# A change to a kernel

A Trainium2 kernel in raw Bass. Each change is traced through the code before it is run; then its result is given, and at the end why.

## The inputs

From the reference program:

~~~python
kernel_name = 'mk_gnn_ffn_d1_gnn_r8_03ea4a'
~~~

The reference program's inputs, by name, type and shape:

~~~text
x: float32 [1250, 1024]
src: int32 [20000]
dst: int32 [20000]
L0_gnn_W: float32 [1024, 1024]
L0_gnn_b: float32 [1024]
L0_ffn_router_w: float32 [8, 1024]
L0_ffn_router_b: float32 [8]
L0_ffn_w1: float32 [8, 512, 1024]
L0_ffn_b1: float32 [8, 512]
L0_ffn_w2: float32 [8, 1024, 512]
L0_ffn_b2: float32 [8, 1024]
L0_ffn_ln_w: float32 [1024]
L0_ffn_ln_b: float32 [1024]
~~~

## The kernel

This version passes the check below. Parts that the changes do not touch are left out, as marked.

~~~python
from contextlib import ExitStack
import concourse.bass as bass
from concourse import mybir
from concourse.alu_op_type import AluOpType as ALU
F32 = mybir.dt.float32
F16 = mybir.dt.float16
F8 = mybir.dt.float8e4
I32 = mybir.dt.int32
U32 = mybir.dt.uint32
ACT = mybir.ActivationFunctionType
AXX = mybir.AxisListType.X
ds = bass.ds
P = 128
N = 1250
NT = -(-N // P)
NP = NT * P
D = 1024
DK = D // P
HALF = 512
E = 20000
EP = P
ET = -(-E // EP)
BIG = 1000.0
NE = 8
FF = 512
FK = FF // P
PIECES = 8
STAGES = 4
NW = 4 * NT
WD = P // 4
WK = NT * WD
MAIN = 5
RING = 16
EXTRA = 2
ETP = ET + MAIN + EXTRA
NSTEP = -(-(ET - MAIN) // EXTRA)
SPLIT = 4096
WORD = 20
NWORD = NW // WORD
OHW = P + WK
COUNT_GROUPS = (0, 1, 2, 3), (4, 5, 6, 7), (8, 9)
NG = len(COUNT_GROUPS)
PART_1, PART_2 = (0, 1), (2,)
STEP_BLOCKS = (0, 1), (2, 3), (4,), (5,), (6,), (7,), (8,), (9,)
NORM_GROUPS = (0,), (1,), (2, 3, 4, 5), (6, 7, 8, 9)
QUARTERS = 4
AGAIN = 4
WSCALE = 256.0
EPS1 = 1e-5
EPS2 = 1e-12
CT = 3
CH = CT * P
CPE = -(-N // CH)
CAP = CPE * CH
NROW = NP + CH
MAXC = NE + 2 * N // CH + 2
EXACT16 = 2048
RANGE_CONSTS, PE_CONSTS, EDGE_CONSTS, ALL_CONSTS = 4, 7, 8, 15
LAST_GROUPS = (0, 1, 2, 3), (4, 5, 6, 7), (8, 9)
ACT_TILES = (0, 1), (4, 5), (8,)
ADDED = LAST_GROUPS[0]
WHOLE = LAST_GROUPS[1] + LAST_GROUPS[2]
BASE = 336
CPT = CAP // P
BIG_STEPS = (EXACT16 // EP - 1 - MAIN) // EXTRA + 1
assert NWORD * WORD == NW and (MAIN + (BIG_STEPS - 1) * EXTRA) * EP < EXACT16
assert CPE & (CPE - 1) == 0
FIRST = 0, 1
FIRST_CH = len(FIRST) * P
FIRST_TILES = 7
PLAN = 32
EARLY = 4
W2AT = DK * FF
WB = 2 * PIECES * D
LO = PIECES * D
class Steps:
    def __init__(self, eng, sem):
        self.eng, self.sem, self.base, self.k = eng, sem, 0, 0
    def enter(self, base):
        self.base, self.k = base, 0
    def did(self, ins):
        self.k += 1
        ins.then_inc(self.sem, 1)
    def wait(self):
        self.eng.wait_ge(self.sem, self.base + self.k)
    def link(self, ins):
        self.did(ins)
        self.wait()
def build(nc, x, src, dst, dst_rows, wst, b, router_w, router_b, b1, b2, ln_w, ln_b,
          x2_rows, cw_rows, acc_rows, slot_table, out):
    ctx = ExitStack()
    with ctx:
        def sb(name, shape, dt):
            return ctx.enter_context(nc.sbuf_tensor(name, shape, dt))
        def sem(name):
            return ctx.enter_context(nc.semaphore(name))
# ... lines 97 to 102 left out
        zeros16 = early[:, at:at + P // 2].bitcast(F16)
# ... lines 104 to 114 left out
        ones16 = sb("ones16", [P, P], F16)
# ... lines 116 to 134 left out
        ct_hi = counts[:, 0:NT * NP // 2].bitcast(F16)
        ct_lo = counts[:, NT * NP // 2:].bitcast(F8)
        at = 0
        step_from = counts[:, at:at + NSTEP]
# ... lines 139 to 148 left out
        at += 2 * NW
        bias_row = counts[0:1, 2 * NP:2 * NP + D]
        span_row = counts[:, at:at + 4 * NW]
        steps_f = span_row[:, 3 * NW:4 * NW]
# ... lines 153 to 159 left out
        words_f = counts[:, at:at + NWORD + 1]
        assert at + NWORD + 1 <= NP
        def strip_cols(w):
            at = NT * NP // 2 + w // 4 * (NP // 4) + w % 4 * 2 * MAIN
            return counts[:, at:at + 2 * MAIN]
        work = sb("work", [P, CT * D], F32)
# ... lines 166 to 180 left out
        deg_s = sb("deg_s", [P, NT], F32)
        deg_f = sb("deg_f", [P, NT], F32)
        q_dis = sb("q_dis", [P, NT], F32)
        dis = sb("dis", [P, NT], F32)
# ... lines 185 to 247 left out
        y_lo = counts[:, at:at + FK * CH // 2].bitcast(F16)
        assert at + FK * CH // 2 <= NT * NP * 3 // 4
        y_out = [work[:, i * D:(i + 1) * D] for i in range(CT)]
        b2_row = [wbuf1[:, 2 * PIECES * D + i * 2 * D:2 * PIECES * D + (i + 1) * 2 * D].bitcast(F32) for i in range(2)]
        fin = [wbuf0[:, r * 2 * D:(r + 1) * 2 * D].bitcast(F32) if r < PIECES
               else stage[:, (r - PIECES) * D:(r - PIECES + 1) * D] for r in range(NT)]
        stats5 = oh_all[:, 0:NT * 12].rearrange("p (r s) -> p r s", s=12)
        mv5 = cw2[:, 0:2 * NT].rearrange("p (r s) -> p r s", s=2)
        sum5, minus5, square5 = [cw[:, i * NT:(i + 1) * NT] for i in range(3)]
        var5, std5, rstd5, q5 = [cw2[:, (2 + i) * NT:(3 + i) * NT] for i in range(4)]
        e_hi = [w[:, 0:PIECES * D] for w in (wbuf0, wbuf1)]
        e_lo = [w[:, PIECES * D:2 * PIECES * D] for w in (wbuf0, wbuf1)]
        onehots = wbuf1[:, 0:(RING + EXTRA) * OHW]
        at = (RING + EXTRA) * OHW
        raw_counts = [wbuf1[:, at + i * 2 * NP:at + (i + 1) * 2 * NP].bitcast(F32) for i in range(2)]
        XT_AT = 2 * (NT - 2) * D
        at += 4 * NP
        raw16 = [wbuf1[:, at + i * NP:at + (i + 1) * NP] for i in range(2)]
        assert at + 2 * NP <= XT_AT
        xt = wbuf1[:, XT_AT:]
        w_hi, w_lo = e_hi[0], e_lo[0]
        hs = wbuf1
        ps = ctx.enter_context(nc.psum_tensor("ps", [P, 8 * HALF], F32))
        def bank(i, n=1):
            return ps[:, i * HALF:(i + n) * HALF]
        count_ps = [bank(0), bank(1)]
        raw_ps = [bank(2)[:, 0:WK], bank(7)[:, 0:WK]]
        xt_ps = bank(3, 2)
        lin_ps = bank(5, 2)
        misc_ps = bank(7)
        deg_lo_ps = misc_ps[:, WK:WK + NT]
        agg_ps = [bank(0, 2), bank(2, 2)]
        x2t_ps = bank(4, 2)
        router_ps = bank(6)
        rank_ps = bank(7)
        up_ps = [ps[:, c * HALF:c * HALF + CH] for c in range(FK)]
        x4_ps = [ps[:, (4 + i) * HALF:(4 + i) * HALF + CH] for i in range(2)]
        down_ps = [bank(6), bank(7)]
        act_step5 = sem("act_step5")
        agg_done = sem("agg_done")
        b_in = sem("b_in")
        bias_hi_done = sem("bias_hi_done")
        bias_in = sem("bias_in")
        bias_lo_done = sem("bias_lo_done")
        blank = sem("blank")
        chunks_done = sem("chunks_done")
        consts_done = sem("consts_done")
        consts_in = sem("consts_in")
        count_done = sem("count_done")
        count_hi_read = sem("count_hi_read")
        cols_done = sem("cols_done")
        deg_lo_added = sem("deg_lo_added")
        deg_lo_done = sem("deg_lo_done")
        lo_read = sem("lo_read")
        lo_turned = sem("lo_turned")
        raw32_done = sem("raw32_done")
        raw_lo_done = sem("raw_lo_done")
        cw_copied = sem("cw_copied")
        cw_done = sem("cw_done")
        cw_in = sem("cw_in")
        cw_stored = sem("cw_stored")
        deg_hi_done = sem("deg_hi_done")
        deg_sqrt = sem("deg_sqrt")
        deg_summed = sem("deg_summed")
        dis_done = sem("dis_done")
        down_done = sem("down_done")
        down_read = sem("down_read")
        dst_rows_in = sem("dst_rows_in")
        dve_step = sem("dve_step")
        dve_step3 = sem("dve_step3")
        dve_step4 = sem("dve_step4")
        dve_step5 = sem("dve_step5")
        e_lo_done = sem("e_lo_done")
        edges_in = sem("edges_in")
        finished = sem("finished")
        first_done = sem("first_done")
        first_hi_done = sem("first_hi_done")
        first_lo_done = sem("first_lo_done")
        gap_done = sem("gap_done")
        gap_exp = sem("gap_exp")
        gelu_done = sem("gelu_done")
        hs_hi_done = sem("hs_hi_done")
        hs_lo_done = sem("hs_lo_done")
        ids_in = sem("ids_in")
        last_adds = sem("last_adds")
        lin_done = sem("lin_done")
        lin_read = sem("lin_read")
        lnb_in = sem("lnb_in")
        mask_done = sem("mask_done")
# ... lines 337 to 406 left out
        def settle(eng):
            eng.sem_inc(carrier, 1)
        def stored(eng, r):
            eng.wait_ge(x2_first_stored, 16 * min(r, FIRST_TILES))
            eng.wait_ge(x2_stored, 16 * r + 16 * max(r - FIRST_TILES, 0))
        def words_of(eng):
            at = 2 * NW
            words = [eng.value_load(ranges[0:1, at + h:at + h + 1], min_val=0, max_val=2 ** WORD - 1) for h in range(NWORD)]
            return words, eng.value_load(ranges[0:1, at + NWORD:at + NWORD + 1], min_val=0, max_val=1)
        def extra_steps(eng, w):
            first = eng.value_load(ranges[0:1, w:w + 1], min_val=0, max_val=ET - 1)
            steps = eng.value_load(ranges[0:1, NW + w:NW + w + 1], min_val=0, max_val=SPLIT ** 2 - 1)
            return first, steps // SPLIT, steps % SPLIT
        block = ctx.enter_context(nc.Block())
        @block.gpsimd
        def _(pool):
# ... lines 423 to 433 left out
            g.affine_select(out=tri, in_=tri, compare_op=ALU.is_gt, fill=0.0, base=0,
                            pattern=[[1, NW]], channel_multiplier=-1).then_inc(consts_done, 1)
            g.iota(iota16, [[1, WK]], base=0, channel_multiplier=0,
                   allow_small_or_imprecise_dtypes=True).then_inc(consts_done, 1)
            pool.wait_ge(blank, 5)
            g.affine_select(out=ident16[:], in_=ident16[:], compare_op=ALU.not_equal, fill=1.0, base=0,
                            pattern=[[-1, P]], channel_multiplier=1).then_inc(consts_done, 1)
            g.affine_select(out=tri16[:], in_=tri16[:], compare_op=ALU.is_gt, fill=0.0, base=0,
                            pattern=[[1, P]], channel_multiplier=-1).then_inc(consts_done, 1)
            for c in (g.memset(ones16[:], 1.0),
                      g.iota(expert_no[:], [[1, NE]], base=0, channel_multiplier=0, allow_small_or_imprecise_dtypes=True),
                      g.iota(first_slot[:], [[CAP, NE]], base=0, channel_multiplier=0,
# ... lines 446 to 451 left out
            def columns(m):
                for w in range(4 * m, 4 * m + 4):
                    first = pool.value_load(ranges[0:1, w:w + 1], min_val=0, max_val=ET - 1)
                    g.tensor_copy(strip_cols(w).rearrange("p (h k) -> p h k", h=2),
                                  edge_cols[:].rearrange("p (h k) -> p h k", h=2)[:, :, ds(first, MAIN)]
                                  ).then_inc(cols_done, 1)
# ... lines 458 to 460 left out
            def split_lo(q, hi, lo):
                s = q % STAGES
                cs = slice(q % PIECES * D, (q % PIECES + 1) * D)
                pool.wait_ge(w_hi_done, q + 1)
                g.tensor_tensor(lo[:, cs], stage[:, s * D:(s + 1) * D], hi[:, cs], ALU.subtract).then_inc(w_lo_done, 1)
            def xs_lo(m):
                pool.wait_ge(xs_hi_done, m + 1)
                g.tensor_tensor(xs[:, D:], xn, xs[:, 0:D], ALU.subtract).then_inc(xs_done, 1)
            def add_lnb(r):
                rs = slice(r * D, (r + 1) * D)
                pool.wait_ge(xn_done, NT + r + 1)
                g.tensor_tensor(t[:, rs], t[:, rs], b_row[:], ALU.add).then_inc(x1b_done, 1)
            def gather_first(i, ids, tiles):
                g.indirect_dma_start(out=gx0[i], out_offset=None, in_=x2_rows[0:CH + tiles * P, :],
                                     in_offset=bass.IndirectOffsetOnAxis(ap=ids[:, i:i + 1].bitcast(U32), axis=0)
                                     ).then_inc(gathered[i], 16)
# ... lines 477 to 499 left out
            def gather_weights(ids):
                for i in range(CT):
                    g.indirect_dma_start(out=cw_next[:, i * NE:(i + 1) * NE], out_offset=None, in_=cw_rows,
                                         in_offset=bass.IndirectOffsetOnAxis(ap=ids[:, i:i + 1].bitcast(U32), axis=0)
                                         ).then_inc(cw_in, 16)
            def gather(rows):
                for i in range(CT):
                    g.indirect_dma_start(out=rows[i], out_offset=None, in_=x2_rows,
                                         in_offset=bass.IndirectOffsetOnAxis(ap=ids[:, i:i + 1].bitcast(U32), axis=0)
                                         ).then_inc(gathered[i], 16)
            def chunk_ids(c, into):
                no = pool.value_load(chunk_at[0:1, ds(c, 1)], min_val=0, max_val=NE * CPE - 1)
                st4.did(g.tensor_copy(into[:], slot_ids[:, ds(no * CT, CT)]))
                st4.wait()
                settle(pool)
# ... lines 515 to 587 left out
            def piece(q, splits):
                if splits:
                    sp.wait_ge(w_lo_done, q - STAGES + 1)
                s = q % STAGES
                sp.dma_start(stage[:, s * D:(s + 1) * D], wst[q // PIECES, q % PIECES]).then_inc(stage_in[s], 16)
# ... lines 593 to 664 left out
        def _(act):
            a = nc.scalar
            scaled_of = Steps(act, w_scaled)
            def split_hi(q, hi):
                s, j = q % STAGES, q % PIECES
                piece = stage[:, s * D:(s + 1) * D]
                act.wait_ge(stage_in[s], (q // STAGES) * 16 + 16)
                scaled_of.link(a.activation(piece, piece, ACT.Copy, scale=WSCALE))
                a.activation(hi[:, j * D:(j + 1) * D], piece, ACT.Copy).then_inc(w_hi_done, 1)
            def sqrt_var(r):
                act.wait_ge(var_done, len(NORM_GROUPS) + r + 1)
                a.activation(std[:, 1:2], std[:, 0:1], ACT.Sqrt).then_inc(std_done, 1)
            def weight_hi(q):
                act.wait_ge(stage_in[q % STAGES], (q // STAGES) * 16 + 16)
                a.activation(w_hi[:, q * D:(q + 1) * D], stage[:, q % STAGES * D:(q % STAGES + 1) * D], ACT.Copy,
                             scale=WSCALE).then_inc(w_hi_done, 1)
            def norm_std(n):
                cs = slice(NORM_GROUPS[n][0], NORM_GROUPS[n][-1] + 1)
                act.wait_ge(var_done, n + 1)
                a.activation(std5[:, cs], var5[:, cs], ACT.Sqrt).then_inc(std_done, 1)
            def xs_hi(m):
                act.wait_ge(xn_done, m + 1)
                if m:
                    act.wait_ge(xt_done, m)
                a.activation(xs[:, 0:D], xn, ACT.Copy).then_inc(xs_hi_done, 1)
            def raw_out(w):
                m, j = w // 4, w % 4
                raw32, hi = [r[m % 2].rearrange("p (h d) -> p h d", d=P)[:, :, j * WD:(j + 1) * WD]
                             for r in (raw_counts, raw16)]
                strip = raw_ps[w % 2].rearrange("p (h d) -> p h d", d=WD)
                act.wait_ge(raw_done, w + 1)
                with act.If(big):
                    if m >= 2:
                        act.wait_ge(raw_lo_done, m - 1)
                    a.activation(raw32, strip, ACT.Copy).then_inc(raw32_done, 1)
                a.activation(hi, strip, ACT.Copy).then_inc(raw_read, 1)
            def count_hi(m, groups):
                for g in groups:
                    his = COUNT_GROUPS[g]
                    q, at = NG * m + g, m * NP + his[0] * P
                    act.wait_ge(count_done, q + 1)
                    a.activation(ct_hi[:, at:at + len(his) * P], count_ps[q % 2][:, 0:len(his) * P], ACT.Copy
                                 ).then_inc(count_hi_read, 1)
            def xt_hi(m):
                act.wait_ge(xt_done, m + 1)
                a.activation(xt[:, m % 2 * 2 * D:m % 2 * 2 * D + D], xt_ps, ACT.Copy).then_inc(xt_hi_done, 1)
            def h_out(m, lin_ps=lin_ps):
                act.wait_ge(lin_done, m + 1)
                a.activation(t[:, m * D:(m + 1) * D], lin_ps, ACT.Copy, scale=1.0 / WSCALE).then_inc(lin_read, 1)
# ... lines 714 to 764 left out
            h_out(NT - 2)
            act.wait_ge(deg_summed, 1)
            a.activation(deg_s[:], deg_f[:], ACT.Sqrt).then_inc(deg_sqrt, 1)
            act.wait_ge(spare_in, 1 + 16 * 3 * CT)
            act.wait_ge(dis_done, 1)
            def hs_hi(m):
                a.activation(hs[:, ds(m * 2 * D, D)], t[:, ds(m * D, D)], ACT.Copy,
                             scale=dis[:, ds(m, 1)]).then_inc(hs_hi_done, 1)
# ... lines 773 to 793 left out
            def first_turned(j):
                act.wait_ge(first_done, j + 1)
                a.activation(x4[:, j * 2 * CH:j * 2 * CH + FIRST_CH], x4_ps[j % 2][:, 0:FIRST_CH], ACT.Copy
                             ).then_inc(first_hi_done, 1)
# ... lines 798 to 805 left out
            def turned(c, j, at=0):
                act.wait_ge(x4_done, c * DK + (j + 1))
                a.activation(x4[:, j * 2 * CH + at:(2 * j + 1) * CH], x4_ps[j % 2][:, at:], ACT.Copy
                             ).then_inc(x4_hi_done, 1)
            def piece_hi(e, j, split):
                s = j % STAGES
                act.wait_ge(stage_in[s], (e + 2) * (16 * PIECES // STAGES) + 16 * (j // STAGES + 1))
                a.activation(split[:, j * D:(j + 1) * D], stage[:, s * D:(s + 1) * D], ACT.Copy,
                             scale=WSCALE).then_inc(w_hi_done, 1)
# ... lines 815 to 838 left out
            def next_bias(e, h, c0):
                act.wait_ge(y_ready_b2, c0 + 1)
                act.dma_start(b2_row[1 - h], b2[ds(e + 1, 1), :].rearrange("o d -> (o d)").partition_broadcast(P)
                              ).then_inc(b2_in[1 - h], 16)
# ... lines 843 to 873 left out
            def sums_of(n):
                for r in ACT_TILES[n]:
                    act.wait_ge(fin_in[r], 16)
                    st5.link(a.activation(junk[0], fin[r], ACT.Copy, accum_out=sum5[:, r:r + 1]))
                    st5.link(a.activation(minus5[:, r:r + 1], sum5[:, r:r + 1], ACT.Copy, scale=-1.0 / D))
                    st5.did(a.activation(junk[1], fin[r], ACT.Square, bias=minus5[:, r:r + 1],
                                         accum_out=square5[:, r:r + 1]))
                st5.wait()
                cs = slice(ACT_TILES[n][0], ACT_TILES[n][-1] + 1)
                a.activation(square5[:, cs], square5[:, cs], ACT.Copy, scale=1.0 / D).then_inc(square5_done, 1)
# ... lines 884 to 897 left out
        def _(dve):
            v = nc.vector
            step = Steps(dve, dve_step)
            def newton(r, x, q, steps):
                steps.link(v.tensor_tensor(q, r, x, ALU.mult))
                steps.link(v.tensor_tensor(q, q, r, ALU.mult))
                steps.link(v.tensor_scalar(q, q, -0.5, 1.5, ALU.mult, ALU.add))
                return v.tensor_tensor(r, r, q, ALU.mult)
            def carry_wait(col):
                v.tensor_copy(hold[:, 0:1], col)
            def layernorm_stats(xm, eps, steps):
                steps.did(v.bn_stats(stats[:, 0:6], xm[0]))
                steps.did(v.bn_stats(stats[:, 6:12], xm[1]))
                steps.wait()
                carry_wait(stats[:, 0:1])
                steps.link(v.bn_aggr(mv[:], stats[:]))
                return v.tensor_scalar(std[:, 0:1], mv[:, 1:2], eps, None, ALU.add)
            def norm_stats(n):
                for r in NORM_GROUPS[n]:
                    for h in range(2):
                        step.did(v.bn_stats(stats5[:, r, 6 * h:6 * h + 6], t[:, r * D + h * HALF:r * D + (h + 1) * HALF]))
                step.wait()
                for r in NORM_GROUPS[n]:
                    step.did(v.bn_aggr(mv5[:, r, :], stats5[:, r, :]))
                step.wait()
                cs = slice(NORM_GROUPS[n][0], NORM_GROUPS[n][-1] + 1)
                v.tensor_scalar(var5[:, cs], mv5[:, cs, 1], EPS1, None, ALU.add).then_inc(var_done, 1)
            def norm_rstd(n):
                cs = slice(NORM_GROUPS[n][0], NORM_GROUPS[n][-1] + 1)
                dve.wait_ge(std_done, n + 1)
                step.link(v.reciprocal(rstd5[:, cs], std5[:, cs]))
                step.link(newton(rstd5[:, cs], var5[:, cs], q5[:, cs], step))
            def xn_of(m):
                v.tensor_scalar(xn, t[:, m * D:(m + 1) * D], mv5[:, m, 0:1], rstd5[:, m:m + 1],
                                ALU.subtract, ALU.mult).then_inc(xn_done, 1)
            def xs_lo(m):
                dve.wait_ge(xs_hi_done, m + 1)
                v.scalar_tensor_tensor(xs[:, D:], xn, 1.0, xs[:, 0:D], ALU.mult, ALU.subtract).then_inc(xs_done, 1)
            def weight_lo(q):
                s, cs = q % STAGES, slice(q * D, (q + 1) * D)
                dve.wait_ge(w_hi_done, q + 1)
                v.scalar_tensor_tensor(w_lo[:, cs], stage[:, s * D:(s + 1) * D], WSCALE, w_hi[:, cs],
                                       ALU.mult, ALU.subtract).then_inc(w_lo_done, 1)
            v.memset(ident[:], 0.0).then_inc(blank, 1)
            v.memset(tri, 1.0).then_inc(blank, 1)
            v.memset(ident16[:], 0.0).then_inc(blank, 1)
            v.memset(zeros16[:], 0.0).then_inc(blank, 1)
            v.memset(tri16[:], 1.0).then_inc(blank, 1)
            step.did(v.memset(pow2[0:1, 0:1], 1.0))
# ... lines 947 to 978 left out
            step.wait()
            v.engine_nop().then_inc(spans_cols, 1)
            dve.wait_ge(x0_in, 16)
            norm_stats(0)
            dve.wait_ge(spans_tr, 1)
            step.did(v.tensor_reduce(span[0:NW, 0:1], misc_ps[0:NW, 0:2 * P], AXX, ALU.max))
            step.link(v.tensor_reduce(span[0:NW, 1:2], misc_ps[0:NW, 2 * P:4 * P], AXX, ALU.max))
            step.link(v.tensor_scalar(span[0:NW, 2:3], span[0:NW, 0:1], -1.0, BIG, ALU.mult, ALU.add))
            step.did(v.tensor_scalar(span[0:NW, 3:4], span[0:NW, 2:3], ET - 1.0, None, ALU.min))
# ... lines 988 to 1005 left out
            dve.wait_ge(spans_ps, 1)
            step.link(v.tensor_copy(span_row[0:1, 0:3 * NW], misc_ps[0:1, 0:3 * NW]))
            step.did(v.tensor_copy(ranges[0:1, 0:NW], span_row[0:1, 2 * NW:3 * NW]))
            step.did(v.scalar_tensor_tensor(steps_f[0:1, :], span_row[0:1, 0:NW], SPLIT + 1.0, span_row[0:1, NW:2 * NW],
# ... lines 1010 to 1023 left out
            def onehot_pair(w, src_col, key_col, slot):
                at = slot * OHW
                v.tensor_scalar(onehots[:, at:at + P], iota16[:, 0:P], src_col, None, ALU.is_equal)
                return v.tensor_scalar(onehots[:, at + P:at + OHW], iota16, float(w * WK), key_col,
                                       ALU.add, ALU.is_equal)
            extras, big = words_of(dve)
            def window_onehots(w):
                cols = strip_cols(w)
                dve.wait_ge(cols_done, w + 1)
                for u in range(MAIN):
# ... lines 1034 to 1036 left out
                    onehot_pair(w, cols[:, u:u + 1], cols[:, MAIN + u:MAIN + u + 1], n % RING).then_inc(onehot_done, 1)
                with dve.If(extras[w // WORD] // 2 ** (w % WORD) % 2):
                    first, s0, s1 = extra_steps(dve, w)
                    with dve.Fori(s0, s1) as i:
                        k = dve.snap(first + MAIN + (i - s0) * EXTRA).with_bounds(min_val=0, max_val=ETP - EXTRA)
                        for u in range(EXTRA):
                            dve.wait_ge(extra_used, i * EXTRA + (u + 1))
                            onehot_pair(w, src_lo[:, ds(k + u, 1)], key[:, ds(k + u, 1)], RING + u).then_inc(extra_done, 1)
            def count_lo(m):
                with dve.If(big):
                    dve.wait_ge(spare_in, 1)
                    dve.wait_ge(raw_read, 4 * m + 4)
                    dve.wait_ge(raw32_done, 4 * m + 4)
                    v.tensor_tensor(raw_lo, raw_counts[m % 2], raw16[m % 2], ALU.subtract).then_inc(raw_lo_done, 1)
                    for g, his in enumerate(COUNT_GROUPS):
                        n, cs = len(his) * P, slice(m * NP + his[0] * P, m * NP + (his[-1] + 1) * P)
                        dve.wait_ge(lo_turned, NG * m + g + 1)
                        v.tensor_tensor(ct_lo[:, cs], count_ps[0][:, 0:n], zero_row[:, 0:n],
                                        ALU.subtract, saturate=False).then_inc(lo_read, 1)
            def xt_lo(m):
                at = m % 2 * 2 * D
                dve.wait_ge(xt_hi_done, m + 1)
                v.tensor_tensor(xt[:, at + D:at + 2 * D], xt_ps, xt[:, at:at + D], ALU.subtract).then_inc(xt_lo_done, 1)
# ... lines 1060 to 1084 left out
                    xn_of(m + 1)
                    norms += 1
                else:
                    xn_of(m + 1)
                    window_onehots(windows[1])
                if not m:
                    weight_lo(5)
                xs_lo(m + 1)
                if not m:
                    weight_lo(6)
                    weight_lo(7)
                window_onehots(windows[2])
                if m:
                    count_lo(blocks[0] - 1)
                window_onehots(windows[3])
                if len(blocks) == 2:
                    window_onehots(windows[4])
                    window_onehots(windows[5])
                xt_lo(m + 1)
                if len(blocks) == 2:
                    window_onehots(windows[6])
                    count_lo(blocks[0])
                    window_onehots(windows[7])
            xn_of(NT - 1)
            xs_lo(NT - 1)
            count_lo(NT - 1)
            xt_lo(NT - 1)
            dve.wait_ge(deg_hi_done, 1)
            step.link(v.tensor_copy(deg_f[:], misc_ps[:, 0:NT]))
            with dve.If(big):
                dve.wait_ge(deg_lo_done, 1)
                v.tensor_tensor(deg_f[:], deg_f[:], deg_lo_ps, ALU.add).then_inc(deg_lo_added, 1)
                dve.wait_ge(deg_lo_added, 1)
            v.engine_nop().then_inc(deg_summed, 1)
            dve.wait_ge(deg_sqrt, 1)
            step.link(v.reciprocal(dis[:], deg_s[:]))
            newton(dis[:], deg_f[:], q_dis[:], step).then_inc(dis_done, 1)
            dve.wait_ge(dis_done, 1)
            def hs_lo(m):
                dve.wait_ge(hs_hi_done, m + 1)
                v.scalar_tensor_tensor(hs[:, ds(m * 2 * D + D, D)], t[:, ds(m * D, D)], dis[:, ds(m, 1)],
                                       hs[:, ds(m * 2 * D, D)], ALU.mult, ALU.subtract).then_inc(hs_lo_done, 1)
            for m in range(NT):
                hs_lo(m)
            st3 = Steps(dve, dve_step3)
            dve.wait_ge(consts_in, 16 * 5)
            dve.wait_ge(rw_hi_done, 1)
            v.scalar_tensor_tensor(rw_lo[:], rw[:], WSCALE, rw_hi[:], ALU.mult, ALU.subtract).then_inc(rw_lo_done, 1)
            st3.link(v.tensor_scalar(first_slot[:], first_slot[:], float(P), None, ALU.mult))
            st3.link(v.tensor_copy(carry[:], first_slot[:]))
            def x2t_lo(r):
                dve.wait_ge(x2t_hi_done, r + 1)
                v.tensor_tensor(x2t[:, D:], x2t_ps, x2t[:, 0:D], ALU.subtract).then_inc(x2t_lo_done, 1)
            def add_agg(r):
                dve.wait_ge(x_again0, 16)
                if r >= AGAIN:
                    dve.wait_ge(x_again1, 16)
                for n in range(2):
                    cs = slice(r * D + n * HALF, r * D + (n + 1) * HALF)
                    dve.wait_ge(agg_done, 2 * r + n + 1)
                    st3.did(v.scalar_tensor_tensor(t[:, cs], agg_ps[r % 2][:, n * HALF:(n + 1) * HALF], dis[:, r:r + 1],
# ... lines 1146 to 1197 left out
            def first_turned(j):
                dve.wait_ge(first_hi_done, j + 1)
                v.tensor_tensor(x4[:, (2 * j + 1) * CH:(2 * j + 1) * CH + FIRST_CH], x4_ps[j % 2][:, 0:FIRST_CH],
                                x4[:, j * 2 * CH:j * 2 * CH + FIRST_CH], ALU.subtract).then_inc(first_lo_done, 1)
            for r in range(NT + 2):
# ... lines 1203 to 1210 left out
                if r == NT + 1:
                    st3.wait()
                    v.engine_nop().then_inc(gap_done, 1)
                if 2 <= r:
                    place(r - 2)
# ... lines 1216 to 1262 left out
            def turned(c, j, at=0):
                dve.wait_ge(x4_hi_done, c * DK + (j + 1))
                v.tensor_tensor(x4[:, (2 * j + 1) * CH + at:(j + 1) * 2 * CH], x4_ps[j % 2][:, at:],
                                x4[:, j * 2 * CH + at:(2 * j + 1) * CH], ALU.subtract).then_inc(x4_lo_done, 1)
            def weights_of(c):
                dve.wait_ge(cw_in, c * (16 * CT) + 16 * CT)
                v.tensor_copy(cw_chunk[:], cw_next[:]).then_inc(cw_copied, 1)
            def piece_lo(e, j, split):
                hi, lo = split
                s = j % STAGES
                dve.wait_ge(w_hi_done, e * PIECES + (2 * PIECES + j + 1))
                v.scalar_tensor_tensor(lo[:, j * D:(j + 1) * D], stage[:, s * D:(s + 1) * D], WSCALE,
                                       hi[:, j * D:(j + 1) * D], ALU.mult, ALU.subtract).then_inc(e_lo_done, 1)
# ... lines 1276 to 1329 left out
            def expert(e, h, pair, split):
# ... lines 1331 to 1333 left out
                if isinstance(e, int) and e == NE - 1:
                    settle(dve)
                    c_last = dve.value_load(last_chunk[:], min_val=NE - 1, max_val=MAXC - 3)
                    with dve.If(c_last > c0):
                        with dve.Fori(c0, c_last) as c:
                            chunk(c, e, h, None)
                    chunk(c_last, e, h, None, last=True)
                else:
                    chunk(c0, e, h, split)
                    with dve.If(c1 > c0 + 1):
                        with dve.Fori(c0 + 1, c1) as c:
                            chunk(c, e, h, None)
            dve.wait_ge(b2_in[0], 16)
# ... lines 1347 to 1353 left out
            v.tensor_copy(needs[:], needs_f[:]).then_inc(needs_done, 1)
            with dve.If(more_first):
                with dve.Fori(1, end_first) as c:
                    chunk(c, 0, 0, None)
            expert(1, 1, 0, (e_hi[0], e_lo[0]))
            with dve.Fori(1, NE // 2 - 1) as pair:
                for h in range(2):
                    expert(pair * 2 + h, h, pair, (e_hi[1 - h], e_lo[1 - h]))
# ... lines 1362 to 1364 left out
            def weigh(r):
                by_act = any(r in pair for pair in ACT_TILES)
                mean, centre = (minus5[:, r:r + 1], ALU.add) if by_act else (mv5[:, r, 0:1], ALU.subtract)
                v.scalar_tensor_tensor(fin[r], fin[r], mean, lnw_row[:], centre, ALU.mult).then_inc(weighed, 1)
            for n, tiles in enumerate(LAST_GROUPS):
                own = tiles
                if n < len(ACT_TILES):
                    own = tiles[len(ACT_TILES[n]):]
                cs = slice(own[0], own[-1] + 1)
                for r in own:
                    dve.wait_ge(fin_in[r], 16)
# ... lines 1376 to 1382 left out
                if n < len(ACT_TILES):
                    st5.did(ins)
                    cs = slice(tiles[0], own[0])
                    dve.wait_ge(square5_done, n + 1)
                    ins = v.tensor_scalar(var5[:, cs], square5[:, cs], EPS2, None, ALU.add)
                    st5.wait()
                ins.then_inc(var5_done, 1)
                cs = slice(tiles[0], tiles[-1] + 1)
                for r in tiles[:-1]:
                    weigh(r)
# ... lines 1393 to 1405 left out
        def _(pe):
# ... lines 1407 to 1409 left out
            for i, vv in enumerate((first_v, last_v)):
                for h in range(2):
                    ins = nc.tensor.transpose(misc_ps[:, (2 * i + h) * P:(2 * i + h + 1) * P], vv[:, h, :], ident[:])
            ins.then_inc(spans_tr, 1)
            pe.wait_ge(spans_n, 1)
            mm(misc_ps[0:1, 0:NW], span[0:NW, 5:6], tri[0:NW, :], start=True, stop=True)
            mm(misc_ps[0:1, NW:2 * NW], span[0:NW, 5:6], ident[0:NW, 0:NW], start=True, stop=True)
            mm(misc_ps[0:1, 2 * NW:3 * NW], span[0:NW, 3:4], ident[0:NW, 0:NW], start=True,
               stop=True).then_inc(spans_ps, 1)
            def transposed(out, rows):
                for j in range(DK):
                    for h in range(2):
                        ins = mm(out[:, j * P:(j + 1) * P], rows[:, h * D + j * P:h * D + (j + 1) * P], ident16[:],
                                 start=(h == 0), stop=(h == 1), skip_group_check=True)
                return ins
            def turn(m):
                pe.wait_ge(xs_done, m + 1)
                if m:
                    pe.wait_ge(xt_lo_done, m)
                transposed(xt_ps, xs).then_inc(xt_done, 1)
            def count_window(w):
# ... lines 1431 to 1434 left out
                for u in range(MAIN):
# ... lines 1436 to 1438 left out
                    mm(o, onehots[:, at:at + P], onehots[:, at + P:at + OHW], start=(u == 0), stop=False,
                       skip_group_check=True).then_inc(onehot_used, 1)
                with pe.If(extras[w // WORD] // 2 ** (w % WORD) % 2):
                    _, s0, s1 = extra_steps(pe, w)
                    with pe.Fori(s0, s1) as i:
                        for u in range(EXTRA):
                            at = (RING + u) * OHW
                            pe.wait_ge(extra_done, i * EXTRA + (u + 1))
                            mm(o, onehots[:, at:at + P], onehots[:, at + P:at + OHW], start=False, stop=False,
                               skip_group_check=True).then_inc(extra_used, 1)
                mm(o[:, m * WD:(m + 1) * WD], ident16[:], ident16[:, j * WD:(j + 1) * WD], start=False, stop=False,
                   skip_group_check=True)
                mm(o[:, 0:1], zeros16, zeros16[:, 0:1], start=False, stop=True, skip_group_check=True).then_inc(raw_done, 1)
            def count_turn(m, groups):
                pe.wait_ge(raw_read, 4 * m + 4)
                for g in groups:
                    his, q = COUNT_GROUPS[g], NG * m + g
                    if q >= 2:
                        pe.wait_ge(count_hi_read, q - 1)
                    for i, hi in enumerate(his):
                        ins = mm(count_ps[q % 2][:, i * P:(i + 1) * P], raw16[m % 2][:, hi * P:(hi + 1) * P], ident16[:],
                                 start=True, stop=True)
                    ins.then_inc(count_done, 1)
            def count_turn_lo(m):
                with pe.If(big):
                    pe.wait_ge(raw_lo_done, m + 1)
                    pe.wait_ge(count_hi_read, NG * (m + 1))
                    for g, his in enumerate(COUNT_GROUPS):
                        if m + g:
                            pe.wait_ge(lo_read, NG * m + g)
                        for i, hi in enumerate(his):
                            ins = mm(count_ps[0][:, i * P:(i + 1) * P], raw_lo[:, hi * P:(hi + 1) * P], ident16[:],
                                     start=True, stop=True)
                        ins.then_inc(lo_turned, 1)
                    pe.wait_ge(lo_read, NG * (m + 1))
                    for r in range(NT):
                        cs = slice(m * NP + r * P, m * NP + (r + 1) * P)
                        ins = mm(deg_lo_ps[:, r:r + 1], ct_lo[:, cs], ones16[:, 0:1], start=(m == 0), stop=(m == NT - 1),
                                 skip_group_check=True)
                    if m == NT - 1:
                        ins.then_inc(deg_lo_done, 1)
            def linear(m, quarter, out=lin_ps):
                if quarter == 0:
                    pe.wait_ge(xt_lo_done, m + 1)
                    if m and out is lin_ps:
                        pe.wait_ge(lin_read, m)
                per = 2 * DK // QUARTERS
                for part in range(quarter * per, (quarter + 1) * per):
                    n, k = part // DK, part % DK
                    if m == 0 and n == 0:
                        pe.wait_ge(w_lo_done, k + 1)
                    at = m % 2 * 2 * D + k * P
                    x_hi, x_lo = xt[:, at:at + P], xt[:, at + D:at + D + P]
                    ws = slice(k * D + n * HALF, k * D + (n + 1) * HALF)
                    o = out[:, n * HALF:(n + 1) * HALF]
                    mm(o, x_hi, w_hi[:, ws], start=(k == 0), stop=False)
                    mm(o, x_hi, w_lo[:, ws], start=False, stop=False)
                    mm(o, x_lo, w_hi[:, ws], start=False, stop=False)
                    if k == DK - 1:
                        if m == 0 and n == 0:
                            pe.wait_ge(bias_in, 16)
                        ins = mm(o, ones16[0:2, :], bias2[0:2, n * HALF:(n + 1) * HALF], start=False, stop=True)
                if quarter == QUARTERS - 1:
                    ins.then_inc(lin_done, 1)
            pe.wait_ge(ranges_done, 1)
            pe.wait_ge(consts_done, ALL_CONSTS)
            turn(0)
            extras, big = words_of(pe)
            for m, blocks in enumerate(STEP_BLOCKS):
                windows = [4 * k + j for k in blocks for j in range(4)]
# ... lines 1509 to 1514 left out
                count_window(windows[2])
                if m:
                    count_turn(blocks[0] - 1, PART_2)
                    count_turn_lo(blocks[0] - 1)
                turn(m + 1)
                if len(blocks) == 2:
                    count_window(windows[3])
                linear(m, 2)
                if len(blocks) == 2:
                    count_window(windows[4])
                    count_window(windows[5])
                    count_turn(blocks[0], PART_1)
                    count_window(windows[6])
                    count_turn(blocks[0], PART_2)
                    count_turn_lo(blocks[0])
                count_window(windows[-1])
                linear(m, 3)
            linear(NT - 2, 0)
            count_turn(NT - 1, PART_1)
            linear(NT - 2, 1)
            count_turn(NT - 1, PART_2)
            count_turn_lo(NT - 1)
            turn(NT - 1)
            pe.wait_ge(count_hi_read, NG * NT)
            for r in range(NT):
                for m in range(NT):
                    cs = slice(m * NP + r * P, m * NP + (r + 1) * P)
                    ins = mm(misc_ps[:, r:r + 1], ct_hi[:, cs], ones16[:, 0:1], start=(m == 0), stop=(m == NT - 1),
                             skip_group_check=True)
            ins.then_inc(deg_hi_done, 1)
            linear(NT - 2, 2)
            linear(NT - 2, 3)
            for quarter in range(QUARTERS):
                linear(NT - 1, quarter, xt_ps)
            def aggregate(r, n):
                o = agg_ps[r % 2][:, n * HALF:(n + 1) * HALF]
                if r >= 2:
                    pe.wait_ge(var_done, len(NORM_GROUPS) + r - 1)
                for m in range(NT):
                    cs = slice(m * NP + r * P, m * NP + (r + 1) * P)
                    at = m * 2 * D + n * HALF
                    if r == 0:
                        pe.wait_ge(hs_lo_done, m + 1)
                    mm(o, ct_hi[:, cs], hs[:, at:at + HALF], start=(m == 0), stop=False, skip_group_check=True)
                    mm(o, ct_hi[:, cs], hs[:, D + at:D + at + HALF], start=False, stop=False, skip_group_check=True)
                with pe.If(big):
                    for m in range(NT):
                        cs = slice(m * NP + r * P, m * NP + (r + 1) * P)
                        at = m * 2 * D + n * HALF
                        mm(o, ct_lo[:, cs], hs[:, at:at + HALF], start=False, stop=False, skip_group_check=True)
                mm(o[:, 0:P], zeros16[:], zeros16[:], start=False, stop=True, skip_group_check=True).then_inc(agg_done, 1)
            def turn2(r):
                pe.wait_ge(xs_done, NT + r + 1)
                pe.wait_ge(x2t_lo_done, r)
                transposed(x2t_ps, xs).then_inc(x2t_done, 1)
            def route(r):
                pe.wait_ge(x2t_lo_done, r + 1)
                pe.wait_ge(mask_done, r)
                if r == 0:
                    pe.wait_ge(rw_lo_done, 1)
                o = router_ps[:, 0:NE]
                for k in range(DK):
                    hi, lo, ws = slice(k * P, (k + 1) * P), slice(D + k * P, D + (k + 1) * P), slice(k * NE, (k + 1) * NE)
                    mm(o, x2t[:, hi], rw_hi[:, ws], start=(k == 0), stop=False)
                    mm(o, x2t[:, hi], rw_lo[:, ws], start=False, stop=False)
                    ins = mm(o, x2t[:, lo], rw_hi[:, ws], start=False, stop=(k == DK - 1))
                ins.then_inc(router_done, 1)
            def rank(r):
                pe.wait_ge(mask_done, r + 1)
                pe.wait_ge(slots_done, r)
                mm(rank_ps[:, 0:NE], tri16[:], mask[:], start=True, stop=True)
                ins = mm(rank_ps[:, NE:2 * NE], ones16[:], mask[:], start=True, stop=True)
                if r == NT - 1:
                    v = N - r * P
                    ins = mm(rank_ps[:, 2 * NE:3 * NE], ones16[0:v, :], mask[0:v, :], start=True, stop=True)
                ins.then_inc(rank_done, 1)
            def turn_first(j, tiles):
                for i in tiles:
                    if j == 0:
                        pe.wait_ge(gathered[i], 16)
                    for h in range(2):
                        ins = mm(x4_ps[j % 2][:, i * P:(i + 1) * P],
                                 gx0[i].bitcast(F16)[:, h * D + j * P:h * D + (j + 1) * P],
                                 ident16[:], start=(h == 0), stop=(h == 1), skip_group_check=True)
                return ins
            pe.wait_ge(count_hi_read, NG * NT)
# ... lines 1601 to 1615 left out
            def turn4(c, j):
                pe.wait_ge(x4_lo_done, c * DK + (j + 1))
                for i in range(CT):
                    if j == 0:
                        pe.wait_ge(gathered[i], c * 16 + 16)
                    for h in range(2):
                        at = c % 2 * (2 * CT * D) + ((2 * i + h) * D + j * P)
                        ins = mm(x4_ps[j % 2][:, i * P:(i + 1) * P], rows16[:, ds(at, P)], ident16[:],
                                 start=(h == 0), stop=(h == 1), skip_group_check=True)
                ins.then_inc(x4_done, 1)
            def up(c, w, wide=CH, first=0):
# ... lines 1627 to 1642 left out
            def up_rest(c, w):
                pe.wait_ge(x4_lo_done, c * DK + (DK + 2))
                def step(j):
                    for f in range(FK):
                        ws, ws_lo = [ds(w + j * FF + (at + f * P), P) for at in (0, LO)]
                        x_hi, x_lo = [x4[:, ds(j * (2 * CH) + at, CH - BASE)] for at in (BASE, CH + BASE)]
                        o = up_ps[f][:, BASE:CH]
                        first = isinstance(j, int)
                        mm(o, wbufs[:, ws], x_hi, start=first, stop=False, skip_group_check=True)
                        mm(o, wbufs[:, ws], x_lo, start=False, stop=False, skip_group_check=True)
                        mm(o, wbufs[:, ws_lo], x_hi, start=False, stop=not first, skip_group_check=True)
                step(0)
                with pe.Fori(1, DK) as j:
                    step(j)
            def down(c, w, last=False):
# ... lines 1658 to 1660 left out
                for i in range(CT):
                    for n in range(2):
                        k = 2 * i + n
                        pe.wait_ge(down_read, c * (2 * CT) + (k + 1))
                        for f in range(FK):
                            if k == 0:
                                pe.wait_ge(y_lo_done, c * FK + (f + 1))
                            ys = slice(f * CH + i * P, f * CH + (i + 1) * P)
                            ws, ws_lo = [wbufs[:, ds(w + (at + W2AT + f * D + n * HALF), HALF)] for at in (0, LO)]
                            mm(down_ps[n], y_hi[:, ys], ws, start=(f == 0), stop=False)
# ... lines 1671 to 1675 left out
            def half_of(c):
                return pe.value_load(chunk_at[0:1, ds(c, 1)], min_val=0, max_val=NE * CPE - 1) // CPE % 2 * WB
            def weights_ready(table, c):
                need = pe.value_load(table[0:1, ds(c, 1)], min_val=FK, max_val=NE * PIECES)
                pe.wait_ge(e_lo_done, need)
                settle(pe)
            pe.wait_ge(w_lo_done, 2 * PIECES)
            for j in range(DK):
                pe.wait_ge(first_lo_done, j + 1)
                for f in range(FK):
                    ws = slice(j * FF + f * P, j * FF + (f + 1) * P)
                    x_hi, x_lo = [x4[:, at:at + FIRST_CH] for at in (2 * j * CH, (2 * j + 1) * CH)]
                    o = up_ps[f][:, 0:FIRST_CH]
# ... lines 1689 to 1714 left out
def kernel(x, src, dst, L0_gnn_W, L0_gnn_b, L0_ffn_router_w, L0_ffn_router_b, L0_ffn_w1, L0_ffn_b1, L0_ffn_w2,
# ... lines 1716 to 1723 left out
    def edge_tiles(a, behind):
        rows = np.full((ET * EP,), behind, a.dtype)
        rows[:E] = a
        return rows.reshape(ET, EP)
# ... lines 1728 to 1748 left out
    args = {k: nc.dram_tensor(k + "_in", a.shape, mybir.dt.from_np(a.dtype), kind="ExternalInput").ap()
            for k, a in arrays.items()}
    y = nc.dram_tensor("out_dram", (NP, D), F32, kind="ExternalOutput").ap()
    scratch = {
        "x2_rows": nc.dram_tensor("x2_rows", (NROW, D), F32).ap(),
        "cw_rows": nc.dram_tensor("cw_rows", (NROW, NE), F32).ap(),
        "acc_rows": nc.dram_tensor("acc_rows", (NROW, D), F32).ap(),
        "slot_table": nc.dram_tensor("slot_table", (NE * CAP, 1), I32).ap(),
# ... lines 1757 to 1761 left out
~~~

## The check

Each version is built for the chip and then run in the instruction-level simulator with its race detector on. The run must end, and the outputs must be finite and agree with the reference within bounds. A version can fail by a data race, a semaphore race, a deadlock, NaN or inf, wrong values, a read of memory that it has not written, or a refusal by the build. The simulator fills memory that was never written with NaN and refuses most reads of bytes that still belong to an earlier tile.

## Change 1, to the kernel above

~~~diff
--- before.py
+++ after.py
@@ -275,7 +275,7 @@
         xt_ps = bank(3, 2)
         lin_ps = bank(5, 2)
         misc_ps = bank(7)
-        deg_lo_ps = misc_ps[:, WK:WK + NT]
+        deg_lo_ps = misc_ps[:, 48:48 + NT]
         agg_ps = [bank(0, 2), bank(2, 2)]
         x2t_ps = bank(4, 2)
         router_ps = bank(6)
@@ -296,8 +296,6 @@
         count_done = sem("count_done")
         count_hi_read = sem("count_hi_read")
         cols_done = sem("cols_done")
-        deg_lo_added = sem("deg_lo_added")
-        deg_lo_done = sem("deg_lo_done")
         lo_read = sem("lo_read")
         lo_turned = sem("lo_turned")
         raw32_done = sem("raw32_done")
@@ -306,6 +304,7 @@
         cw_done = sem("cw_done")
         cw_in = sem("cw_in")
         cw_stored = sem("cw_stored")
+        deg_done = sem("deg_done")
         deg_hi_done = sem("deg_hi_done")
         deg_sqrt = sem("deg_sqrt")
         deg_summed = sem("deg_summed")
@@ -1111,11 +1110,8 @@
             xt_lo(NT - 1)
             dve.wait_ge(deg_hi_done, 1)
             step.link(v.tensor_copy(deg_f[:], misc_ps[:, 0:NT]))
-            with dve.If(big):
-                dve.wait_ge(deg_lo_done, 1)
-                v.tensor_tensor(deg_f[:], deg_f[:], deg_lo_ps, ALU.add).then_inc(deg_lo_added, 1)
-                dve.wait_ge(deg_lo_added, 1)
-            v.engine_nop().then_inc(deg_summed, 1)
+            dve.wait_ge(deg_done, 1)
+            v.tensor_tensor(deg_f[:], deg_f[:], deg_lo_ps, ALU.add).then_inc(deg_summed, 1)
             dve.wait_ge(deg_sqrt, 1)
             step.link(v.reciprocal(dis[:], deg_s[:]))
             newton(dis[:], deg_f[:], q_dis[:], step).then_inc(dis_done, 1)
@@ -1471,12 +1467,6 @@
                                      start=True, stop=True)
                         ins.then_inc(lo_turned, 1)
                     pe.wait_ge(lo_read, NG * (m + 1))
-                    for r in range(NT):
-                        cs = slice(m * NP + r * P, m * NP + (r + 1) * P)
-                        ins = mm(deg_lo_ps[:, r:r + 1], ct_lo[:, cs], ones16[:, 0:1], start=(m == 0), stop=(m == NT - 1),
-                                 skip_group_check=True)
-                    if m == NT - 1:
-                        ins.then_inc(deg_lo_done, 1)
             def linear(m, quarter, out=lin_ps):
                 if quarter == 0:
                     pe.wait_ge(xt_lo_done, m + 1)
@@ -1543,6 +1533,14 @@
                              skip_group_check=True)
             ins.then_inc(deg_hi_done, 1)
             linear(NT - 2, 2)
+            mm(deg_lo_ps, zeros16[:], zeros16[:, 0:NT], start=True, stop=False, skip_group_check=True)
+            with pe.If(big):
+                for r in range(NT):
+                    for m in range(NT):
+                        cs = slice(m * NP + r * P, m * NP + (r + 1) * P)
+                        mm(deg_lo_ps[:, r:r + 1], ct_lo[:, cs], ones16[:, 0:1], start=False, stop=False,
+                           skip_group_check=True)
+            mm(deg_lo_ps, zeros16[:], zeros16[:, 0:NT], start=False, stop=True, skip_group_check=True).then_inc(deg_done, 1)
             linear(NT - 2, 3)
             for quarter in range(QUARTERS):
                 linear(NT - 1, quarter, xt_ps)
~~~

### Trace

1. The hunks, in order.
- Layout hunk: `deg_lo_ps` moves from `misc_ps[:, WK:WK + NT]` to `misc_ps[:, 48:48 + NT]`. It is still in bank 7.
- Semaphore hunks: `deg_lo_added` and `deg_lo_done` go, and `deg_done` comes.
- Vector hunk: the add of `deg_lo_ps` leaves `If(big)`. It now waits on `deg_done` and increments `deg_summed` itself. The nop goes.
- `count_turn_lo` hunk: the ten matmuls per m and the increment of `deg_lo_done` go.
- Tensor hunk after `linear(NT - 2, 2)`: a zero matmul with start, a guarded 100-matmul sum over `ct_lo`, and a zero matmul with stop that increments `deg_done`.

2. Geometry. NT = 10, WD = 32 and WK = 320. The old columns were 320 to 329 of bank 7. The new ones are 48 to 57, fp32 bytes 192 to 231 of the 2 KiB bank. `raw_ps[1]` is columns 0 to 319 of bank 7, so the new columns lie inside the strip of odd windows. The high degree is in columns 0 to 9. The two degree results share no bytes.

3. Can the new columns overwrite a strip still needed? The last odd window is w = 39. `count_turn(NT - 1, ...)` executes `pe.wait_ge(raw_read, 4 * m + 4)`, which is 40, and `raw_out` increments `raw_read` once per window on the copy out of the strip. All 40 strips are read before the new matmuls. No `count_window` follows. That wait closes the question.

4. Values with `big` false. The first matmul has lhsT `zeros16` [128,128], rhs `zeros16[:, 0:NT]` and output [128,10]. It writes zeros with start and sets the bits of ten columns. The last one adds zero. `deg_lo_ps` is then 0 and `deg_f` stays the high sum. `zeros16` holds zeros from `v.memset(zeros16[:], 0.0)`, and `aggregate` later uses it for the same purpose, so it has to be live beyond this point.

5. Values with `big` true. The old form opened each column with start at m = 0. The new form starts the group once and then uses `start=False` for r = 0..9 and m = 0..9. Column r gets ten additions: the first trip r=0,m=0 reads `ct_lo` columns 0:128, a middle trip r=4,m=5 reads 5·1280+512 = 6912 up to 7040, and the last r=9,m=9 reads 12672 up to 12800. Those lows are complete, because `count_turn_lo(9)` keeps `pe.wait_ge(lo_read, NG * (m + 1))` = 30. The sum is the same.

6. Does the new start destroy the high degree? Per the Trainium skill's PSUM page, the start flag clears written bits of the whole bank in the written quadrants and leaves data. The high-degree group ended at m = NT - 1 for every r before `deg_hi_done`, and nothing accumulates there afterwards. Columns 0 to 9 keep their numbers.

7. Vector operands. `v.tensor_tensor(deg_f[:], deg_f[:], deg_lo_ps, ALU.add)` has one SBUF and one PSUM input, which is legal. `deg_f` was written by a linked copy, so `step` waits for it. The add increments `deg_summed` on completion, ScalarE waits `act.wait_ge(deg_summed, 1)`, and VectorE continues only after `deg_sqrt`. The later `newton` read of `deg_f` is therefore ordered after the add. The removed nop takes no needed order away.

8. Deadlock? VectorE waits on `deg_done`. PE reaches it after `linear(NT - 2, 2)`; quarter 2 contains no wait on VectorE (the waits for m = 8 belong to quarter 0). Earlier needs, `xs_done`, `xt_lo_done`, `raw_lo_done` and `lo_read` among them, come from VectorE work printed ahead of its degree wait. `h_out(NT - 2)` stands before ScalarE's wait on `deg_summed` and needs only PE. `linear(NT - 1, 0, xt_ps)` needs `xt_lo_done` 10, given by `xt_lo(NT - 1)` before the degree wait. No cycle appears. `deg_done` is raised once and awaited once.

9. Which accesses to bank 7 are now neighbours? PE executes `ins.then_inc(deg_hi_done, 1)`, then `linear(NT - 2, 2)` in banks 5 and 6, then `mm(deg_lo_ps, ...)` in bank 7. VectorE executes `dve.wait_ge(deg_hi_done, 1)` and then `v.tensor_copy(deg_f[:], misc_ps[:, 0:NT])`, a read of bank 7 on all four quadrants. Is that read ordered before the new PE write? PE has no wait between `deg_hi_done` and the new matmul. The only semaphore linked to the copy is `step`, which only VectorE awaits. `deg_done` runs the other way and guards just the second read. Nothing orders the pair.

10. Does time separate them? Quarter 2 of `linear` has parts 8 to 11, three 512-column matmuls each, so 12 matmuls at about 216 ns, some 2.6 µs. The copy is short and would usually be over, unless VectorE is late from `xt_lo(NT - 1)`. This is slack, not an ordering. The Trainium skill's PSUM page says that two engines on the same bank and quadrant must be separated by a semaphore even when they touch different columns, and a read beside a TensorE write raises a collision. Disjoint bytes 0 to 39 and 192 to 231 do not excuse it.

11. Did the earlier order have this pair? Before the change the last write to bank 7 before the copy was the high-degree group, and the low sums were issued ahead of it on PE. PE's next printed bank-7 writes, in `rank`, wait on `mask_done`. So the copy had no PE write beside it. The zero matmuls also sit outside `If(big)`, so the pair is present for every input.

12. The later add reads bank 7 after `deg_done`, which is on the last new matmul; matmuls complete in order, so that read is safe. Between it and `rank(0)` the wait on `mask_done` covers the bank.

13. Weighing. Values, slots, operands and semaphore counts close. The remaining fault is the VectorE copy of columns 0 to 9 beside the PE zero matmul into columns 48 to 57 of bank 7, with no edge. A detector that works by bank should report it; one that works only by bytes or by simulated overlap would let the kernel through. The forecast is a PSUM bank conflict, with real doubt over that granularity.

Verdict before the run: it fails with a data race (chance of passing: 36 in 100).

### Result

The version failed with a data race.

~~~text
PsumBankConflict: PSUM bank conflict (core 0): DVE READ(ps) and the earlier PE WRITE(ps) both use PSUM bank 7, partitions 0-31, and nothing orders them: the earlier instruction is PE instruction #1095 and engine DVE is only synchronized with PE instructions through #1082.
Prior Instruction I-13847 :  PE Matmult out=[dt.float32@ps_set+3632:[[4096, 128], [1, 10]]] in=[dt.float16@rows_and_counts_set+320:[[25344, 128], [1, 10]], dt.float16@rows_and_counts_set+320:[[25344, 128], [1, 128]]] start_tensor_calc=True stop_tensor_calc=False tile_size=(128, 128) tile_position=(0, 0) 
Current Instruction I-7726 : DVE TensorCopy wait:S[deg_hi_done]>=1 out=[dt.float32@deg_f_set:[[10, 128], [1, 10]]] in=[dt.float32@ps_set+3584:[[4096, 128], [1, 10]]]  update:S[dve_step]++1
~~~

## Trying a fix

Step 9 found this pair: PE #1095 is the zero matmul at +3632 (column 48), the VectorE copy reads +3584 (column 0), and `deg_hi_done` carries PE only through #1082. The copy must wait for `deg_done`; it needs no new semaphore.

~~~diff
--- before.py
+++ after.py
@@ -1110,6 +1110,6 @@
             xt_lo(NT - 1)
             dve.wait_ge(deg_hi_done, 1)
+            dve.wait_ge(deg_done, 1)
             step.link(v.tensor_copy(deg_f[:], misc_ps[:, 0:NT]))
-            dve.wait_ge(deg_done, 1)
             v.tensor_tensor(deg_f[:], deg_f[:], deg_lo_ps, ALU.add).then_inc(deg_summed, 1)
             dve.wait_ge(deg_sqrt, 1)
~~~

Both VectorE reads of bank 7 now follow `deg_done`, on the last new matmul, and `rank` still waits on `mask_done`. PE reaches that increment without needing the copy, so no cycle arises. The start flag leaves columns 0 to 9 intact. Counts are unchanged. The remaining doubts are a left-out access to bank 7 and how the simulator treats columns whose bits were cleared; both look small. Chance of passing: 90 in 100.

The patched version passed the check.

The run confirms that moving the wait ends the reported conflict and that no second fault shows in the check; the patched version was not run on a chip. The patch cures the fault: the copy now follows the last PE write that it can meet in bank 7. It gives up the copy's possible overlap with `linear(NT - 2, 2)` and the low sums. The kept wait on `deg_hi_done` adds no order of its own. The try's "must" is too strong: a wait on PE for the copy, ahead of the first zero matmul, would order the pair as well. That `rank` comes after the two reads rests on the increments of `mask_done`, which are in left-out lines.

## Why change 1 failed

The deciding rule is the one on the Trainium skill's PSUM page, applied by the check: two engines on one bank and quadrant need ordering whatever the columns. Before change 1 the low sums were issued ahead of the high-degree group, so `deg_hi_done` covered them too, and no PE write to bank 7 stood beside the copy.

On a chip an overlap would raise `PSUM_COLLISION` and can corrupt the read. The 12 matmuls, about 2.6 µs warm, make it a matter of timing (not run).

The trace in hindsight. The forecast was right, by the right cause, and step 9 decided it. One phrase in step 9 is false: "`linear(NT - 2, 2)` in banks 5 and 6". Parts 8 to 11 all give n = 1, so only bank 6 is written. The last sentence of step 5, "The sum is the same", is false too when `big` is true: in the old form the ten starts at m = 0 cleared each other's written bits over all of bank 7, as step 6 says a start does, so the m = 1 matmuls with `start=False` overwrote at least columns 0 to 8 of `deg_lo_ps` instead of adding. The new form, with one start, adds all ten terms; this plays no part in the failure. The 12 matmuls of step 10 recount correctly. The result settles the doubt in step 13: for two engines' accesses to PSUM, as here, the detector works by bank and quadrant, not by bytes. The patched version keeps change 1's single low sum behind `linear(NT - 2, 2)` and moves only VectorE's wait. Step 4 takes the lifetime of `zeros16` from its later use; its layout is partly left out, and the message shows only where it is read.

To carry over. When matmuls are moved behind the increment that releases another engine's PSUM read, check whether they write the bank of that read in a quadrant that it reads, even in other columns. If they do, each of them has to be ordered before or after the read: for example, the read waits for the last of them, or the first of them waits for the read.
